# A change to a kernel

A Trainium2 kernel in Tile for eight cores. Each change is traced through the code before it is run; then its result is given, and at the end why.

## The inputs

From the reference program:

~~~python
kernel_name = 'mk_xattn_seq_d2_seqx_r8_6352cd'
~~~

The reference program's inputs, by name, type and shape, before any split over the cores:

~~~text
x: bfloat16 [64, 128, 160]
ctx_2048: bfloat16 [64, 77, 256]
fside_S_0: bfloat16 [128]
L0_xattn_a1_wq: bfloat16 [160, 1280]
L0_xattn_a1_wk: bfloat16 [160, 1280]
L0_xattn_a1_wv: bfloat16 [160, 1280]
L0_xattn_a1_wo: bfloat16 [1280, 160]
L0_xattn_a1_bo: bfloat16 [160]
L0_xattn_a2_wq: bfloat16 [160, 1280]
L0_xattn_a2_wk: bfloat16 [256, 1280]
L0_xattn_a2_wv: bfloat16 [256, 1280]
L0_xattn_a2_wo: bfloat16 [1280, 160]
L0_xattn_a2_bo: bfloat16 [160]
L0_xattn_ff_w1: bfloat16 [160, 1280]
L0_xattn_ff_b1: bfloat16 [1280]
L0_xattn_ff_w2: bfloat16 [640, 160]
L0_xattn_ff_b2: bfloat16 [160]
L0_xattn_ln1_g: bfloat16 [160]
L0_xattn_ln1_b: bfloat16 [160]
L0_xattn_ln2_g: bfloat16 [160]
L0_xattn_ln2_b: bfloat16 [160]
L0_xattn_ln3_g: bfloat16 [160]
L0_xattn_ln3_b: bfloat16 [160]
L1_xattn_W_q: bfloat16 [160, 160]
L1_xattn_W_k: bfloat16 [256, 160]
L1_xattn_W_v: bfloat16 [256, 160]
L1_xattn_W_k_ip: bfloat16 [256, 160]
L1_xattn_W_v_ip: bfloat16 [256, 160]
L1_xattn_W_out: bfloat16 [160, 160]
L1_xattn_b_out: bfloat16 [160]
~~~

## The kernel

This version passes the check below.

~~~python
import numpy as np
import concourse.bass as bass
import concourse.tile as tile
from concourse import mybir
BF = mybir.dt.bfloat16
F32 = mybir.dt.float32
AF = mybir.ActivationFunctionType
OP = mybir.AluOpType
AX = mybir.AxisListType
NB = 8
H = 20
C = 160
T = 77
TT = 73
def input_shard_spec():
    return {
        "x": (("core_a", "core_b", "hbm"), None, None),
        "ctx_2048": (("core_a", "core_b", "hbm"), None, None),
    }
def _consts():
    p = np.arange(128)
    c = np.zeros((128, 352), np.float32)
    for f in range(4):
        c[:, f] = ((p // 8) % 4) == f
    for h in range(H):
        c[:, 4 + h] = (p // 8) == h
        c[:, 24 + h] = (16 + (p % 32) // 8) == h
    col = np.arange(C)
    c[:80, 44:204] = (p[:80, None] // 4) == (col[None, :] // 8)
    c[:, 204:332] = np.eye(128)
    c[:, 332:352] = (p[:, None] % 32) == np.arange(H)[None, :]
    return c
class _Engine:
    def __init__(self, eng, name, sch):
        self.eng, self.name, self.sch = eng, name, sch
    def __getattr__(self, op):
        f = getattr(self.eng, op)
        def call(*a, **kw):
            out = kw.get("out", a[0] if a else None)
            ins = [v for v in list(a[1:]) + list(kw.values()) if hasattr(v, "shape") and hasattr(v, "dtype")]
            self.sch.note(self.name, op, out, ins, kw)
            return f(*a, **kw)
        return call
class _Engines:
    def __init__(self, nc, sch):
        self.nc = nc
        self.tensor = _Engine(nc.tensor, "pe", sch)
        self.vector = _Engine(nc.vector, "v", sch)
        self.scalar = _Engine(nc.scalar, "a", sch)
        self.gpsimd = _Engine(nc.gpsimd, "p", sch)
        self.sync = nc.sync
def _cols(ap):
    n = 1
    for d in ap.shape[1:]:
        n *= d
    return n
class Sched:
    def __init__(self):
        self.free = {"pe": 0.0, "a": 0.0, "v": 0.0, "p": 0.0}
        self.streams = []
        self.t, self.last = 0.0, None
        self.banks, self.bank_free = [], {}
        self.kind = False
        self.filler = None
        self.count = {}
        self.wrote = None
    def hop(self, src, dst):
        if not src or src == dst:
            return 0.0
        return 200.0 if src == "pe" else 230.0 if dst == "pe" else 135.0
    def note(self, eng, op, out, ins, kw):
        n = max([_cols(x) for x in ins + [out]]) if out is not None else 0
        t0 = self.free[eng]
        if self.last != eng:
            t0 = max(t0, self.t + self.hop(self.last, eng))
        if eng == "pe":
            rows = ins[0].shape[0]
            n = _cols(out)
            tick = int(t0 // TICK)
            c = max(26.0, n * 0.513 + 2) if self.count.get(tick - 1, 0) >= 3060 else max(30.0, n * 0.833)
            if kw.get("tile_position") is not None and rows < 128:
                c = (c + (24 if rows == 64 else 36)) * max(rows, 32) / 128.0
            self.count[tick] = self.count.get(tick, 0) + n * rows / 128.0
        elif eng == "a":
            c = 55 + 0.833 * n
            for key in ("bias", "scale"):
                if hasattr(kw.get(key), "shape"):
                    c += 94
        elif eng == "v":
            psum = any(x.dtype == F32 and "bank" in str(x.tensor.name) for x in ins)
            if op == "reciprocal":
                c = 85 + 5.4 * _cols(out)
            elif op in ("tensor_tensor", "tensor_reduce", "scalar_tensor_tensor", "bn_stats", "reduce_sum") or psum:
                c = 65 + 1.04 * n
            else:
                c = 65 + 0.5 * n
        else:
            c = 70 + (1.0 if op in ("tensor_copy", "memset") else 4.3 if op == "tensor_scalar" else 2.05) * n
        self.cost = c
        if eng != "pe" and self.last == eng and any(str(x.tensor.name) == self.wrote for x in ins):
            t0 += 127
        self.wrote = str(out.tensor.name) if out is not None else None
        self.free[eng] = self.t = t0 + c
        self.last = eng
    def spawn(self, gen, rank, at=None):
        e = {"gen": gen, "ready": self.t if at is None else at, "need": 0, "eng": "v", "order": rank, "done": False, "join": [], "last": None}
        self.streams.append(e)
        self.step(e, first=True)
        return e
    def step(self, e, first=False):
        saved = (self.t, self.last)
        self.t, self.last = e["ready"], None if first else e["last"]
        self.t = max(self.t, e.get("start", 0))
        try:
            w = next(e["gen"])
        except StopIteration:
            e["done"] = True
            self.streams.remove(e)
            w = 0
        e["acc"] = max(e.get("acc", 0), self.t)
        e["ready"], e["last"], e["join"] = e["acc"], self.last, []
        if isinstance(w, tuple):
            w, e["ready"] = w
            e["last"] = "pe"
        if isinstance(w, list):
            e["join"], e["need"], e["eng"] = w, 0, "v"
        elif isinstance(w, str) and w[0].isdigit():
            e["need"], e["eng"], e["cons"] = int(w[0]), "pe", "any" if w[1] == "*" else w[1]
        else:
            e["need"], e["eng"] = 0, w or "v"
        if first:
            self.t, self.last = saved
    def at(self, eng):
        return min(self.free["a"], self.free["v"]) if eng == "any" else self.free[eng]
    def start(self, e):
        if any(not j["done"] for j in e["join"]):
            return None
        t = max([e["ready"]] + [j["ready"] for j in e["join"]])
        if e["need"]:
            if len(self.banks) < e["need"]:
                return None
            t = max(t, sorted(self.bank_free[b] for b in self.banks)[e["need"] - 1])
        return t + self.hop(e["last"], e["eng"])
    def run(self):
        while self.streams:
            best = None
            for e in self.streams:
                t = self.start(e)
                if t is None:
                    continue
                k = max(t, self.at(e["eng"]))
                if e["need"]:
                    k = max(k, self.at(e["cons"]) - LEAD)
                key = (k, e["order"])
                if best is None or key < best[0]:
                    best = (key, e, t)
            assert best, "no stream can go on"
            if TRACE is not None:
                e0 = best[1]
                r0 = max([e0["ready"]] + [j["ready"] for j in e0["join"]])
                TRACE.append((best[2], e0["order"], e0["gen"].__name__, e0["eng"], best[2] - r0, max(0, self.at(e0["eng"]) - best[2]), e0["need"], e0["gen"].gi_frame.f_lineno if not e0["gen"].gi_yieldfrom else e0["gen"].gi_yieldfrom.gi_frame.f_lineno))
            _, e, t = best
            if e["eng"] == "pe" and self.filler:
                self.filler(t)
            e["start"] = t - self.hop(e["last"], e["eng"])
            e["ready"] = e["start"]
            self.step(e)
class K:
    def __init__(self, tc, ins, outs, wp, ap, pp):
        self.sch = Sched()
        self.tc, self.nc, self.ins, self.outs = tc, _Engines(tc.nc, self.sch), ins, outs
        self.wp, self.ap_, self.pp = wp, ap, pp
        self.kept, self.bank, self.held = {}, [], {}
        for i in range(8):
            t = pp.tile([128, 512], F32, name="bank%d" % i)
            self.sch.banks.append(i)
            self.sch.bank_free[i] = 0.0
            self.bank.append(t)
    def wt(self, shape, dt, name):
        return self.wp.tile(shape, dt, name=name)
    def lt(self, lane, name, shape, dt):
        key = "%s_%s" % (name, lane)
        if key not in self.kept:
            self.kept[key] = self.ap_.tile(shape, dt, name=key)
        return self.kept[key]
    def sm(self, dt=F32):
        t = min(self.sch.banks, key=lambda b: self.sch.bank_free[b])
        self.sch.banks.remove(t)
        ap = self.bank[t][:]
        if dt != F32:
            ap = ap.bitcast(dt)
        self.held[id(ap)] = (t, ap)
        return ap
    def free(self, *aps):
        for ap in aps:
            t, _ = self.held.pop(id(ap))
            self.sch.banks.append(t)
            self.sch.bank_free[t] = self.sch.t + 100
    def act(self, out, in_, func, **kw):
        kind = func == AF.Gelu
        if kind != self.sch.kind:
            self.sch.kind = kind
            self.sch.free["a"] += 1283
            if not kind:
                self.nc.nc.scalar.preload_act_table_set("natural_log_exp_and_others")
        self.nc.scalar.activation(out, in_, func, **kw)
    def lighter(self, n):
        f, t = self.sch.free, self.sch.t
        return "a" if max(f["a"], t) + 0.833 * n <= max(f["v"], t) + 1.04 * n + BIAS else "v"
    def ev(self, e, out, in_):
        if e == "any":
            e = self.lighter(_cols(out))
        if e == "a":
            self.nc.scalar.activation(out, in_, AF.Copy)
        else:
            self.nc.vector.tensor_copy(out, in_)
    def filler(self, t):
        sch = self.sch
        if not sch.banks:
            return
        t0 = sch.free["pe"]
        n = int((t - t0 - 60) / 275)
        if n <= 0:
            return
        b = min(sch.banks, key=lambda b: sch.bank_free[b])
        if sch.bank_free[b] > t0:
            return
        keep = (sch.t, sch.last)
        sch.t, sch.last = t0, "pe"
        while t - sch.free["pe"] > FILL_GAP:
            tick = int(sch.free["pe"] // TICK)
            have, part = sch.count.get(tick, 0), (sch.free["pe"] / TICK) % 1.0
            if have >= FILL * part:
                sch.free["pe"] = min(t, sch.free["pe"] + 150)
                continue
            self.nc.tensor.matmul(self.bank[b][:], lhsT=self.idt[:], rhs=self.ones[:, 0:512], start=True, stop=True)
        sch.t, sch.last = keep
    def load(self):
        nc, ins = self.nc, self.ins
        S, A, G = nc.sync, nc.scalar, nc.gpsimd
        tab = nc.nc.inline_tensor(_consts(), name="ktab")
        self.cst = self.wt([128, 352], F32, "cst")
        self.x = self.wt([128, NB, C], BF, "xin")
        S.dma_start(out=self.x[:], in_=ins["x"].rearrange("b p f -> p b f"))
        A.dma_start(out=self.cst[:], in_=tab[:, :])
        vec = self.wt([32, 128], BF, "vec")
        nc.vector.memset(vec[:], 0.0)
        names = ["ln1_g", "ln1_b", "ln2_g", "ln2_b", "ln3_g", "ln3_b"]
        for i, n in enumerate(names):
            a = ins["L0_xattn_" + n]
            G.dma_start(out=vec[i:i + 1, :], in_=a[0:128].unsqueeze(0))
            G.dma_start(
                out=vec[6 + i:7 + i, :].rearrange("o (g k) -> o g k", g=4),
                in_=a[128:160].unsqueeze(0).unsqueeze(0).to_broadcast([1, 4, 32]))
        A.dma_start(out=vec[12:22, :], in_=ins["L0_xattn_ff_b1"].rearrange("(c p) -> c p", p=128))
        A.dma_start(out=vec[22:23, :], in_=ins["fside_S_0"].unsqueeze(0))
        def proj(n, q, q2):
            w = ins[n]
            m = self.wt([128, 1280], BF, n + "m")
            t = self.wt([128, 1280], BF, n + "t")
            q.dma_start(out=m[:], in_=w[0:128, :])
            for g in range(4):
                q2.dma_start(out=t[32 * g:32 * g + 32, :], in_=w[128:160, :])
            return m, t
        self.wq1 = proj("L0_xattn_a1_wq", S, A)
        self.wk1 = proj("L0_xattn_a1_wk", S, A)
        self.wv1 = proj("L0_xattn_a1_wv", S, A)
        self.ctx = self.lt("a3", "P", [128, H, 128], BF)[:].rearrange("p h q -> p (h q)")[0:T, 0:NB * 256].rearrange("p (b f) -> p b f", f=256)
        S.dma_start(out=self.ctx, in_=ins["ctx_2048"].rearrange("b t f -> t b f"))
        self.ipc = self.wt([32, 256], BF, "ipc")
        for b in range(NB):
            G.dma_start(out=self.ipc[4 * b:4 * b + 4, :], in_=ins["ctx_2048"][b, TT:T, :])
        def whole(n, k, q, width=C):
            t = self.wt([128, k, width], BF, n + "w")
            q.dma_start(out=t[:], in_=ins[n].rearrange("(c p) n -> p c n", p=128))
            return t
        self.wo1 = whole("L0_xattn_a1_wo", 10, S)
        self.wk2 = whole("L0_xattn_a2_wk", 2, A, 1280)
        self.wv2 = whole("L0_xattn_a2_wv", 2, S, 1280)
        self.wq2 = proj("L0_xattn_a2_wq", A, S)
        self.wo2 = whole("L0_xattn_a2_wo", 10, S)
        self.w1 = proj("L0_xattn_ff_w1", A, S)
        self.w2 = whole("L0_xattn_ff_w2", 5, S)
        self.Wk = whole("L1_xattn_W_k", 2, A)
        self.Wv = whole("L1_xattn_W_v", 2, S)
        self.Wki = whole("L1_xattn_W_k_ip", 2, A)
        self.Wvi = whole("L1_xattn_W_v_ip", 2, S)
        def square(n):
            m = self.wt([128, 256], BF, n + "m")
            t = self.wt([32, 256], BF, n + "t")
            A.dma_start(out=m[:, 0:C], in_=ins[n][0:128, :])
            S.dma_start(out=t[:, 0:C], in_=ins[n][128:160, :])
            for w in (m, t):
                rep = w[:, 128:160].unsqueeze(1)
                nc.gpsimd.tensor_copy(
                    w[:, 160:256].rearrange("p (g k) -> p g k", g=3),
                    rep.to_broadcast([rep.shape[0], 3, 32]))
            return m, t
        self.Wq = square("L1_xattn_W_q")
        self.Wo = square("L1_xattn_W_out")
        self.bias = self.wt([1, 4, C], BF, "bias")
        for i, n in enumerate(["L0_xattn_a1_bo", "L0_xattn_a2_bo", "L0_xattn_ff_b2", "L1_xattn_b_out"]):
            G.dma_start(out=self.bias[:, i, :], in_=ins[n].unsqueeze(0))
        self.idt = self.wt([128, 128], BF, "idt")
        nc.vector.tensor_copy(self.idt[:], self.cst[:, 204:332])
        self.ones = self.wt([128, 512], BF, "ones")
        nc.vector.memset(self.ones[:], 1.0)
        self.bb = self.wt([128, 4, C], F32, "bb")
        for j in range(2):
            ps = self.sm()
            nc.tensor.matmul(ps[:, 0:320], lhsT=self.ones[0:1, 0:128], rhs=self.bias[0:1, 2 * j:2 * j + 2, :].rearrange("o i c -> o (i c)"), start=True, stop=True)
            nc.vector.tensor_copy(self.bb[:, 2 * j:2 * j + 2, :].rearrange("p i c -> p (i c)"), ps[:, 0:320])
            self.free(ps)
        self.cols = self.wt([128, 32], F32, "cols")
        ps = self.sm(BF)
        nc.tensor.transpose(ps[:, 0:32], vec[:, :], self.idt[0:32, 0:32])
        nc.vector.tensor_copy(self.cols[:], ps[:, 0:32])
        self.free(ps)
        self.lnb = self.wt([128, 2], F32, "lnb")
        nc.vector.memset(self.lnb[:, 0:1], 0.5 * 17 * float(np.log(2.0)))
        nc.vector.memset(self.lnb[:, 1:2], 1e-5)
        self.sel = self.wt([128, H, 128], BF, "sel")
        nc.gpsimd.tensor_copy(self.sel[:], self.cst[:, 332:352].unsqueeze(2).to_broadcast([128, H, 128]))
        self.y = self.x
        self.xr = self.wt([128, NB, C], F32, "xr")
    def ctx_all(self):
        nc = self.nc
        self.ctxT = self.wt([128, 2, NB, T], BF, "ctxT")
        for k in range(2):
            for b0 in range(0, NB, 4):
                ps = self.sm(BF)
                for i in range(4):
                    nc.tensor.transpose(ps[:, i * 80:i * 80 + T], self.ctx[:, b0 + i, 128 * k:128 * k + 128], self.idt[0:T, 0:T])
                nc.vector.tensor_copy(
                    self.ctxT[:, k, b0:b0 + 4, :],
                    ps[:, 0:320].rearrange("p (b t) -> p b t", t=80)[:, :, 0:T])
                self.free(ps)
    def ip_all(self):
        nc = self.nc
        sq = self.lt(0, "ipsq", [32, 256], F32)
        ss = self.lt(0, "ipss", [32, 4], F32)
        nc.vector.tensor_tensor(out=sq[:], in0=self.ipc[:], in1=self.ipc[:], op=OP.mult)
        nc.vector.reduce_sum(ss[:, 0:1], sq[:], axis=AX.X)
        self.inv_norm(ss[:, 2:3], ss[:, 0:1], ss[:, 1:2])
        ipn = self.lt(0, "ipn", [32, 256], BF)
        nc.vector.tensor_scalar(out=ipn[:], in0=self.ipc[:], scalar1=ss[:, 2:3], scalar2=None, op0=OP.mult)
        ipT = self.lt(0, "ipT", [128, 2, 32], BF)
        self.ipnT = self.wt([128, 2, 32], BF, "ipnT")
        ps = self.sm(BF)
        for k in range(2):
            nc.tensor.transpose(ps[:, 32 * k:32 * k + 32], self.ipc[:, 128 * k:128 * k + 128], self.idt[0:32, 0:32])
            nc.tensor.transpose(ps[:, 64 + 32 * k:96 + 32 * k], ipn[:, 128 * k:128 * k + 128], self.idt[0:32, 0:32])
        nc.vector.tensor_copy(ipT[:], ps[:, 0:64].rearrange("p (k n) -> p k n", k=2))
        nc.vector.tensor_copy(self.ipnT[:], ps[:, 64:128].rearrange("p (k n) -> p k n", k=2))
        self.free(ps)
        self.kip = self.wt([128, 2, NB, H, 4], BF, "kip")
        for m in range(2):
            ps = self.sm()
            n = 128 if m == 0 else 32
            for k in range(2):
                nc.tensor.matmul(ps[0:n, 0:32], lhsT=self.Wki[:, k, 128 * m:128 * m + n], rhs=ipT[:, k, :], start=(k == 0), stop=(k == 1))
            for b in range(NB):
                nc.vector.tensor_tensor(
                    out=self.kip[0:n, m, b],
                    in0=ps[0:n, 4 * b:4 * b + 4].unsqueeze(1).to_broadcast([n, H, 4]),
                    in1=self.cst[0:n, 4 + 20 * m:24 + 20 * m].unsqueeze(2).to_broadcast([n, H, 4]), op=OP.mult)
            self.free(ps)
        self.vip = self.wt([80, NB, C], BF, "vip")
        ipR = self.lt(0, "O", [128, H, 64], BF)[:].rearrange("p h d -> p (h d)").rearrange("p (k b h n) -> p k b h n", k=2, b=NB, n=4)
        for k in range(2):
            nc.gpsimd.tensor_copy(
                ipR[:, k], ipT[:, k, :].rearrange("p (b n) -> p b n", n=4).unsqueeze(2).to_broadcast([128, NB, H, 4]))
        for b in range(NB):
            ps = self.sm()
            for k in range(2):
                nc.tensor.matmul(ps[0:80, 0:C], lhsT=ipR[:, k, b].rearrange("p h n -> p (h n)"), rhs=self.Wvi[:, k, :], start=(k == 0), stop=(k == 1))
            nc.vector.tensor_tensor(out=self.vip[:, b, :], in0=ps[0:80, 0:C], in1=self.cst[0:80, 44:204], op=OP.mult)
            self.free(ps)
    def inv_norm(self, out, sumsq, tmp):
        nc = self.nc
        nc.vector.tensor_scalar(out=tmp, in0=sumsq, scalar1=1e-24, scalar2=None, op0=OP.max)
        self.act(tmp, tmp, AF.Ln, scale=2.0 ** 17)
        self.act(out, tmp, AF.Exp, scale=-0.5, bias=self.lnb[0:out.shape[0], 0:1])
    def ctx_attn2(self, b, ln):
        nc = self.nc
        kT = self.kT2(ln)
        yield "2*"
        pss = [self.sm(), self.sm()]
        for g in range(2):
            for i in range(5):
                for k in range(2):
                    c = (5 * g + i) * 128
                    nc.tensor.matmul(pss[g][:, i * 80:i * 80 + T], lhsT=self.wk2[:, k, c:c + 128],
                                     rhs=self.ctxT[:, k, b, :], start=(i == 0 and k == 0), stop=(k == 1), skip_group_check=True)
        t = self.sch.t
        for g in range(2):
            yield "any", t
            self.ev("any", kT[:, 5 * g:5 * g + 5, :], pss[g][:, 0:400].rearrange("p (c t) -> p c t", t=80)[:, :, 0:T])
            self.free(pss[g])
        V = self.V(ln)
        yield "3*"
        cs = ((0, 512), (512, 512), (1024, 256))
        pss = [self.sm() for _ in cs]
        for ps, (c, n) in zip(pss, cs):
            for k in range(2):
                nc.tensor.matmul(ps[0:T, 0:n], lhsT=self.ctxT[:, k, b, :], rhs=self.wv2[:, k, c:c + n], start=(k == 0), stop=(k == 1))
        t = self.sch.t
        for j, (ps, (c, n)) in enumerate(zip(pss, cs)):
            yield "any", t
            self.ev("any", V[0:T, c // 64:(c + n) // 64, 0:64], ps[0:T, 0:n].rearrange("p (h d) -> p h d", d=64))
            self.free(ps)
    def V(self, ln):
        return self.lt(ln, "V", [128, H, 65], BF)
    def QK(self, ln):
        return self.lt(ln, "QK", [128, 20, 128], BF)
    def kT2(self, ln):
        return self.QK(ln)[:, 10:20, :].rearrange("p c t -> p (c t)")[:, 0:10 * T].rearrange("p (c t) -> p c t", t=T)
    def ctx_l1(self, b, ln):
        nc = self.nc
        yield "1a"
        ps = self.sm()
        for m in range(2):
            for k in range(2):
                w = self.Wk[:, k, 0:128] if m == 0 else self.Wk[:, k, 128:160]
                n = 128 if m == 0 else 32
                nc.tensor.matmul(ps[0:n, m * 128:m * 128 + TT], lhsT=w, rhs=self.ctxT[:, k, b, 0:TT], start=(k == 0), stop=(k == 1))
        Km, Kt, Vx, M = self.l1_ctx(ln)
        ks = self.lt(ln, "ks", [128, 2, TT], BF)
        yield "a"
        self.ev("a", ks[:, 0, :], ps[:, 0:TT])
        self.ev("a", ks[0:32, 1, :], ps[0:32, 128:128 + TT])
        self.free(ps)
        yield "p"
        for dst, n, m in ((Km, 128, 0), (Kt, 32, 1)):
            nc.gpsimd.tensor_tensor(
                out=dst[0:n], in0=ks[0:n, m, :].unsqueeze(1).to_broadcast([n, 4, TT]),
                in1=self.cst[0:n, 0:4].unsqueeze(2).to_broadcast([n, 4, TT]), op=OP.mult)
        yield "1a"
        ps = self.sm()
        for k in range(2):
            nc.tensor.matmul(ps[0:TT, 0:C], lhsT=self.ctxT[:, k, b, 0:TT], rhs=self.Wv[:, k, :], start=(k == 0), stop=(k == 1))
        for k in range(2):
            nc.tensor.matmul(ps[0:TT, 160:164], lhsT=self.ctxT[:, k, b, 0:TT], rhs=self.ipnT[:, k, 4 * b:4 * b + 4], start=(k == 0), stop=(k == 1))
        for k in range(2):
            nc.tensor.matmul(ps[0:TT, 256:256 + TT], lhsT=self.ctxT[:, k, b, 0:TT], rhs=self.ctxT[:, k, b, 0:TT], start=(k == 0), stop=(k == 1))
        yield "a"
        self.ev("a", Vx[:, :, 0:8], ps[0:TT, 0:C].rearrange("p (h d) -> p h d", d=8))
        self.ev("a", M[:], ps[0:TT, 256:256 + TT])
        yield "v"
        nc.vector.tensor_copy(Vx[:, :, 9:13], ps[0:TT, 160:164].unsqueeze(1).to_broadcast([TT, H, 4]))
        self.free(ps)
    def l1_ctx(self, ln):
        new = "Vx_%s" % ln not in self.kept
        r = (self.lt(ln, "Km", [128, 4, TT], BF), self.lt(ln, "Kt", [32, 4, TT], BF),
             self.lt(ln, "Vx", [TT, H, 13], BF), self.lt(ln, "M", [TT, TT], BF))
        if new:
            self.nc.gpsimd.memset(r[2][:, :, 8:9], 1.0)
        return r
    def ln_T(self, x, li, ln, nT, b):
        nc = self.nc
        yield "v"
        st = self.lt(ln, "st", [128, 6], F32)
        mv = self.lt(ln, "mv", [128, 4], F32)
        nc.vector.bn_stats(out=st[:], in_=x)
        nc.vector.bn_aggr(out=mv[:, 0:2], in_=st[:])
        yield "a"
        self.act(mv[:, 2:3], mv[:, 1:2], AF.Ln, bias=self.lnb[:, 1:2])
        self.act(mv[:, 2:3], mv[:, 2:3], AF.Exp, scale=-0.5)
        yield "p"
        nh = self.lt(ln, "nh", [128, 256], BF)
        nc.gpsimd.tensor_scalar(out=nh[:, 0:C], in0=x, scalar1=mv[:, 0:1], scalar2=mv[:, 2:3], op0=OP.subtract, op1=OP.mult)
        nc.gpsimd.tensor_copy(nh[:, C:256].rearrange("p (g k) -> p g k", g=3), nh[:, 128:160].unsqueeze(1).to_broadcast([128, 3, 32]))
        yield "1v"
        ps = self.sm(BF)
        for m in range(2):
            nc.tensor.transpose(ps[:, m * 128:m * 128 + 128], nh[:, m * 128:m * 128 + 128], self.idt[:])
        yield "v"
        for m in range(2):
            g = 6 * m + 2 * li
            nc.vector.tensor_scalar(out=nT[:, m, :], in0=ps[:, m * 128:m * 128 + 128],
                                    scalar1=self.cols[:, g:g + 1], scalar2=self.cols[:, g + 1:g + 2], op0=OP.mult, op1=OP.add)
        self.free(ps)
        nc.gpsimd.tensor_tensor(out=self.xr[:, b, :], in0=x, in1=self.bb[:, li, :], op=OP.add)
    def proj_T(self, banks, nT, chunks, mains=True, tails=True, n=128):
        nc = self.nc
        if mains:
            for o, cs in zip(banks, chunks):
                for i, (w, c) in enumerate(cs):
                    nc.tensor.matmul(o[:, i * n:i * n + n], lhsT=w[0][:, c:c + 128], rhs=nT[:, 0, :], start=(i == 0), stop=False, skip_group_check=True)
        if tails:
            for i in range(4):
                for j, (o, cs) in enumerate(zip(banks, chunks)):
                    if i < len(cs):
                        w, c = cs[i]
                        g = 32 * (j % 4)
                        nc.tensor.matmul(o[:, i * n:i * n + n], lhsT=w[1][g:g + 32, c:c + 128], rhs=nT[g:g + 32, 1, :], start=False, stop=True,
                                         tile_position=(g, 0), skip_group_check=True)
    def neg_max_T(self, nm, ln):
        nc = self.nc
        yield "1v"
        ps = self.sm(BF)
        for g in range(4):
            nc.tensor.transpose(ps[32 * g:32 * g + 32, 0:128], nm[:, :], self.idt[:], tile_position=(0, 32 * g))
        o = self.lt(ln, "nmT", [128, 128], BF)
        yield "v"
        nc.vector.tensor_copy(o[:], ps[:, 0:128])
        self.free(ps)
        return o
    def nm_tile(self, ln):
        new = "nm_%s" % ln not in self.kept
        nm = self.lt(ln, "nm", [128, 32], BF)
        if new:
            self.nc.gpsimd.memset(nm[:, H:32], 0.0)
        return nm
    def pT_L0(self, qT, kT, nk, ln):
        nc = self.nc
        nm = self.nm_tile(ln)
        wd, per = (128, 4) if nk == 128 else (80, 5)
        for c0 in range(0, 10, per):
            yield "2v"
            n = min(per, 10 - c0)
            pss = [self.sm(), self.sm()]
            for i in range(n):
                for par in range(2):
                    r, c = 64 * par, c0 + i
                    nc.tensor.matmul(pss[par][:, i * wd:i * wd + nk], lhsT=qT[r:r + 64, c, :], rhs=kT[r:r + 64, c, :],
                                     start=True, stop=True, tile_position=(r, 0))
            t0 = self.sch.t
            for par in range(2):
                yield "v", t0
                nc.vector.tensor_reduce(
                    out=nm[:, 2 * c0:2 * c0 + 2 * n].rearrange("p (i j) -> p j i", j=2)[:, par, :],
                    in_=pss[par][:, 0:n * wd].rearrange("p (i k) -> p i k", k=wd)[:, :, 0:nk], axis=AX.X, op=OP.max, negate=True)
                self.free(pss[par])
        nmT = yield from self.neg_max_T(nm, ln)
        P = self.lt(ln, "P", [128, H, 128], BF)
        for ts in ((0, 1), (2,)):
            yield "%da" % (2 * len(ts))
            pss = {t: [self.sm(), self.sm()] for t in ts}
            n = 4 if len(ts) == 2 else 2
            for t in ts:
                for i in range(n):
                    for par in range(2):
                        r, c = 64 * par, 4 * t + i
                        nc.tensor.matmul(pss[t][par][0:nk, i * 128:i * 128 + 128], lhsT=kT[r:r + 64, c, :], rhs=qT[r:r + 64, c, :],
                                         start=(i == 0), stop=False, tile_position=(r, 0), skip_group_check=True)
            for i in range(n):
                for t in ts:
                    for par in range(2):
                        r, h = 64 * par + 32 * (t % 2), 8 * t + 2 * i + par
                        nc.tensor.matmul(pss[t][par][0:nk, i * 128:i * 128 + 128], lhsT=self.sel[r:r + 32, h, 0:nk], rhs=nmT[r:r + 32, :],
                                         start=False, stop=True, tile_position=(r, 0), skip_group_check=True)
            t0 = self.sch.t
            for t in ts:
                for par in range(2):
                    yield "a", t0
                    self.act(P[0:nk, 8 * t + n * par:8 * t + n * par + n, :], pss[t][par][0:nk, 0:n * 128].rearrange("p (i q) -> p i q", q=128), AF.Exp, scale=0.125)
                    self.free(pss[t][par])
        return P
    def slot(self, h):
        return h - h % 8 + (h % 2) * (4 if h < 16 else 2) + (h % 8) // 2
    def attn_out(self, P, nk, wo, ln, b, before=None):
        nc = self.nc
        V = self.V(ln)
        O = self.lt(ln, "O", [128, H, 64], BF)
        rl = self.lt(ln, "rl", [128, H], F32)
        fork = self.sch.t
        for h0, n in ((0, 7), (7, 7), (14, 6)):
            yield "1*", fork
            ps = self.sm()
            for k in range(n):
                h = h0 + k
                nc.tensor.matmul(ps[:, k * 65:k * 65 + 65], lhsT=P[0:nk, self.slot(h), :], rhs=V[0:nk, h, :], start=True, stop=True)
            t = self.sch.t
            if h0 == 14 and before:
                before()
            v = ps[:, 0:65 * n].rearrange("p (h e) -> p h e", e=65)
            rr = rl[:, h0:h0 + n].unsqueeze(2)
            o = O[:, h0:h0 + n, :]
            yield "v", t
            nc.vector.reciprocal(rr, v[:, :, 64:65])
            f = self.sch.free
            if max(f["a"], t) + 0.833 * 64 * n < max(f["v"], t) + 1.04 * 64 * n + BIAS and f["p"] < f["v"] + 2000:
                yield "a", t
                self.ev("a", o, v[:, :, 0:64])
                self.free(ps)
                yield "p", self.sch.t
                nc.gpsimd.tensor_tensor(out=o, in0=o, in1=rr.to_broadcast([128, n, 64]), op=OP.mult)
            else:
                nc.vector.tensor_tensor(out=o, in0=v[:, :, 0:64], in1=rr.to_broadcast([128, n, 64]), op=OP.mult)
                self.free(ps)
        Of = O[:].rearrange("p h d -> p (h d)")
        OT = self.lt(ln, "OT", [128, 10, 128], BF)
        yield "2v"
        pss = []
        for c0, n in ((0, 7), (7, 3)):
            ps = self.sm(BF)
            for c in range(n):
                nc.tensor.transpose(ps[:, c * 128:c * 128 + 128], Of[:, (c0 + c) * 128:(c0 + c) * 128 + 128], self.idt[:])
            pss.append(ps)
        t = self.sch.t
        for ps, (c0, n) in zip(pss, ((0, 7), (7, 3))):
            yield "v", t
            nc.vector.tensor_copy(OT[:, c0:c0 + n, :].rearrange("p c q -> p (c q)"), ps[:, 0:128 * n])
            self.free(ps)
        yield "1v"
        ps = self.sm()
        for c in range(10):
            nc.tensor.matmul(ps[:, 0:C], lhsT=OT[:, c, :], rhs=wo[:, c, :], start=(c == 0), stop=(c == 9))
        yield "v"
        nc.vector.tensor_tensor(out=self.xr[:, b, :], in0=ps[:, 0:C], in1=self.xr[:, b, :], op=OP.add)
        self.free(ps)
    def attn(self, b, ln, nT3):
        nc = self.nc
        new = "V_%s" % ln not in self.kept
        V, QK = self.V(ln), self.QK(ln)
        if new:
            nc.gpsimd.memset(V[:, :, 64:65], 1.0)
        nT = self.lt(ln, "nT", [128, 2, 128], BF)
        yield from self.ln_T(self.x[:, b, :], 0, ln, nT, b)
        cs = [(self.wq1 if c < 10 else self.wk1, (c % 10) * 128) for c in range(20)]
        yield "4*"
        pss = [self.sm() for _ in range(4)]
        self.proj_T(pss, nT, [cs[4 * j:4 * j + 4] for j in range(4)])
        t = self.sch.t
        for j in range(4):
            yield "any", t
            self.ev("any", QK[:, 4 * j:4 * j + 4, :].rearrange("p c q -> p (c q)"), pss[j])
            self.free(pss[j])
        yield "4*"
        pss = [self.sm() for _ in range(4)]
        self.proj_T(pss[0:1], nT, [cs[16:20]], tails=False)
        vt = [(pss[1][:, 0:256], 1024, 256), (pss[2], 0, 512), (pss[3], 512, 512)]
        for o, c, n in vt:
            nc.tensor.matmul(o, lhsT=nT[:, 0, :], rhs=self.wv1[0][:, c:c + n], start=True, stop=False, skip_group_check=True)
        for g, (o, c, n) in enumerate(vt):
            r = 32 * g + 32
            nc.tensor.matmul(o, lhsT=nT[r:r + 32, 1, :], rhs=self.wv1[1][r:r + 32, c:c + n], start=False, stop=True, tile_position=(r, 0), skip_group_check=True)
        self.proj_T(pss[0:1], nT, [cs[16:20]], mains=False)
        t = self.sch.t
        yield "any", t
        self.ev("any", QK[:, 16:20, :].rearrange("p c q -> p (c q)"), pss[0])
        self.free(pss[0])
        for g, (o, c, n) in enumerate(vt):
            yield "any", t
            self.ev("any", V[:, c // 64:(c + n) // 64, 0:64], o.rearrange("p (h d) -> p h d", d=64))
            self.free(pss[g + 1])
        P = yield from self.pT_L0(QK[:, 0:10, :], QK[:, 10:20, :], 128, ln)
        ctx = []
        yield from self.attn_out(P, 128, self.wo1, ln, b, lambda: ctx.append(self.sch.spawn(self.ctx_attn2(b, ln), b)))
        yield from self.ln_T(self.xr[:, b, :], 1, ln, nT, b)
        cs = [(self.wq2, c * 128) for c in range(10)]
        yield "3*"
        pss = [self.sm() for _ in range(3)]
        self.proj_T(pss, nT, [cs[0:4], cs[4:8], cs[8:10]])
        t = self.sch.t
        for j in range(3):
            n = min(4, 10 - 4 * j)
            yield "any", t
            self.ev("any", QK[:, 4 * j:4 * j + n, :].rearrange("p c q -> p (c q)"), pss[j][:, 0:128 * n])
            self.free(pss[j])
        yield ctx
        P = yield from self.pT_L0(QK[:, 0:10, :], self.kT2(ln), T, ln)
        yield from self.attn_out(P, T, self.wo2, ln, b)
        yield from self.ln_T(self.xr[:, b, :], 2, ln, nT3, b)
    def ff(self, bs, nT):
        nc = self.nc
        N = 128 * len(bs)
        per = 512 // N
        gT = self.lt("f", "gT", [128, 5, 128 * GROUP], BF)[:, :, 0:N]
        hT = self.lt("f", "hT", [128, 5, 128 * GROUP], BF)[:, :, 0:N]
        cs = [(self.w1, c * 128) for c in range(10)]
        nb = -(-5 // per)
        yield "%da" % nb
        pss = [self.sm() for _ in range(nb)]
        self.proj_T(pss, nT, [cs[5 + per * j:min(10, 5 + per * j + per)] for j in range(nb)], n=N)
        yield "a"
        for c in range(5):
            self.act(gT[:, c, :], pss[c // per][:, (c % per) * N:(c % per) * N + N], AF.Gelu, bias=self.cols[:, 17 + c:18 + c])
        self.free(*pss)
        yield "%dv" % nb
        pss = [self.sm() for _ in range(nb)]
        self.proj_T(pss, nT, [cs[per * j:min(5, per * j + per)] for j in range(nb)], n=N)
        for c in range(5):
            yield "v"
            nc.vector.scalar_tensor_tensor(out=hT[:, c, :], in0=pss[c // per][:, (c % per) * N:(c % per) * N + N], scalar=self.cols[:, 12 + c:13 + c],
                                           in1=gT[:, c, :], op0=OP.add, op1=OP.mult)
            if c == 4 or (c + 1) % per == 0:
                self.free(pss[c // per])
        for i, b in enumerate(bs):
            yield "1v"
            ps = self.sm()
            for c in range(5):
                nc.tensor.matmul(ps[:, 0:C], lhsT=hT[:, c, i * 128:i * 128 + 128], rhs=self.w2[:, c, :], start=(c == 0), stop=(c == 4))
            yield "v"
            nc.vector.tensor_tensor(out=self.xr[:, b, :], in0=ps[:, 0:C], in1=self.xr[:, b, :], op=OP.add)
            self.free(ps)
            self.ready_l1(b)
    def l1(self, b, ln):
        nc = self.nc
        ctx = self.sch.spawn(self.ctx_l1(b, ln), b)
        Km, Kt, Vx, M = self.l1_ctx(ln)
        kip = [self.kip[:, 0, b].rearrange("p h n -> p (h n)"), self.kip[0:32, 1, b].rearrange("p h n -> p (h n)")]
        vip = self.vip[:, b, :]
        x = self.xr[:, b, :]
        sc = 8.0 ** -0.5
        yield "p"
        xb = self.lt(ln, "xb", [128, C], BF)
        nc.gpsimd.tensor_copy(xb[:], x)
        nc.gpsimd.tensor_tensor(out=x, in0=x, in1=self.bb[:, 3, :], op=OP.add)
        xT = yield from self.transpose160(xb, "xT", ln)
        yield "1*"
        ps = self.sm()
        for m in range(2):
            o = ps[:, m * 128:m * 128 + 128]
            nc.tensor.matmul(o, lhsT=self.Wq[0][:, m * 128:m * 128 + 128], rhs=xT[:, 0, :], start=True, stop=False)
            nc.tensor.matmul(o, lhsT=self.Wq[1][:, m * 128:m * 128 + 128], rhs=xT[0:32, 1, :], start=False, stop=True)
        yield "any"
        qT = self.lt(ln, "qT", [128, 2, 128], BF)
        self.ev("any", qT[:].rearrange("p m q -> p (m q)"), ps[:, 0:256])
        self.free(ps)
        yield [ctx]
        nm = self.nm_tile(ln)
        gr = [(32 * (j % 4), j // 4, (Km, Kt)[j // 4]) for j in range(5)]
        yield "5v"
        pss = []
        for r, m, kk in gr:
            ps = self.sm()
            nc.tensor.matmul(ps[:, 0:4 * TT], lhsT=qT[r:r + 32, m, :], rhs=kk[r:r + 32].rearrange("p f t -> p (f t)"),
                             start=True, stop=True, tile_position=(r, 0))
            pss.append(ps)
        t = self.sch.t
        for j, ps in enumerate(pss):
            yield "v", t
            nc.vector.tensor_reduce(out=nm[:, 4 * j:4 * j + 4],
                                    in_=ps[:, 0:4 * TT].rearrange("p (f t) -> p f t", f=4), axis=AX.X, op=OP.max, negate=True)
            self.free(ps)
        nmT = yield from self.neg_max_T(nm, ln)
        P = self.lt(ln, "P1", [TT, 5, 512], BF)
        for js in ((0, 1, 2, 3), (4,)):
            yield "%da" % len(js)
            pss = {j: self.sm() for j in js}
            for f in range(4):
                for j in js:
                    r, m, kk = gr[j]
                    nc.tensor.matmul(pss[j][0:TT, f * 128:f * 128 + 128], lhsT=kk[r:r + 32, f, :], rhs=qT[r:r + 32, m, :],
                                     start=(f == 0), stop=False, tile_position=(r, 0), skip_group_check=True)
            for f in range(4):
                for j in js:
                    r, m, kk = gr[j]
                    nc.tensor.matmul(pss[j][0:TT, f * 128:f * 128 + 128], lhsT=self.sel[r:r + 32, 4 * j + f, 0:TT], rhs=nmT[r:r + 32, :],
                                     start=False, stop=True, tile_position=(r, 0), skip_group_check=True)
            t = self.sch.t
            for j in js:
                yield "a", t
                self.act(P[:, j, :], pss[j][0:TT, :], AF.Exp, scale=sc)
                self.free(pss[j])
        pv = self.lt(ln, "pv", [128, H, 13], F32)
        for js in ((0, 1, 2), (3, 4)):
            yield "4v" if js[0] == 0 else "2v"
            if js[0] == 0:
                pp = self.sm()
                for h in range(H):
                    nc.tensor.matmul(pp[:, h * 13:h * 13 + 13], lhsT=P[:, h // 4, (h % 4) * 128:(h % 4) * 128 + 128], rhs=Vx[:, h, :], start=True, stop=True)
            pss = [self.sm() for _ in js]
            for j, ps in zip(js, pss):
                nc.tensor.matmul(ps[0:TT, :], lhsT=M[:, :], rhs=P[:, j, :], start=True, stop=True)
            t = self.sch.t
            if js[0] == 0:
                yield "any", t
                self.ev("any", pv[:].rearrange("p h e -> p (h e)"), pp[:, 0:260])
                self.free(pp)
            for j, ps in zip(js, pss):
                yield "v", t
                nc.vector.tensor_tensor(out=P[:, j, :], in0=ps[0:TT, :], in1=P[:, j, :], op=OP.mult)
                self.free(ps)
        w = self.lt(ln, "w", [128, 8, H], F32)
        zs = self.lt(ln, "zs", [128, 100], F32)
        yield "1v"
        ps = self.sm()
        nc.tensor.matmul(ps[:, 20:100], lhsT=qT[:, 0, :], rhs=kip[0], start=True, stop=False)
        nc.tensor.matmul(ps[:, 20:100], lhsT=qT[0:32, 1, :], rhs=kip[1], start=False, stop=True)
        for h in range(H):
            nc.tensor.matmul(ps[:, h:1 + h], lhsT=P[:, h // 4, (h % 4) * 128:(h % 4) * 128 + 128], rhs=self.ones[0:TT, 0:1], start=True, stop=True)
        yield "v"
        nc.vector.tensor_copy(zs[:], ps[:, 0:100])
        self.free(ps)
        txt = self.lt(ln, "txt", [128, C], F32)
        nc.vector.reciprocal(w[:, 0, :].unsqueeze(2), pv[:, :, 8:9])
        nc.vector.tensor_tensor(out=w[:, 1, :], in0=zs[:, 0:20], in1=w[:, 0, :], op=OP.mult)
        nc.vector.tensor_tensor(out=w[:, 1, :], in0=w[:, 1, :], in1=w[:, 0, :], op=OP.mult)
        nc.vector.tensor_scalar(out=w[:, 1, :], in0=w[:, 1, :], scalar1=1e-24, scalar2=None, op0=OP.max)
        nc.gpsimd.tensor_tensor(out=txt[:].rearrange("p (h d) -> p h d", d=8), in0=pv[:, :, 0:8],
                                in1=w[:, 0, :].unsqueeze(2).to_broadcast([128, H, 8]), op=OP.mult)
        self.sch.last, self.sch.t = "v", self.sch.free["v"]
        yield "a"
        self.act(w[:, 1, :], w[:, 1, :], AF.Ln, scale=2.0 ** 17)
        self.act(w[:, 2, :], w[:, 1, :], AF.Exp, scale=-0.5, bias=self.lnb[:, 0:1])
        yield "v"
        nc.vector.tensor_tensor(out=w[:, 3, :], in0=w[:, 2, :], in1=w[:, 0, :], op=OP.mult)
        fu = self.lt(ln, "fu", [128, H, 4], F32)
        nc.vector.tensor_tensor(out=fu[:], in0=pv[:, :, 9:13], in1=w[:, 3, :].unsqueeze(2).to_broadcast([128, H, 4]), op=OP.mult)
        nc.vector.scalar_tensor_tensor(out=fu[:], in0=fu[:], scalar=0.5 / sc, in1=zs[:, 20:100].rearrange("p (h n) -> p h n", n=4), op0=OP.mult, op1=OP.add)
        nc.vector.tensor_reduce(out=w[:, 4, :], in_=fu[:], axis=AX.X, op=OP.max)
        nc.vector.tensor_tensor(out=fu[:], in0=fu[:], in1=w[:, 4, :].unsqueeze(2).to_broadcast([128, H, 4]), op=OP.subtract)
        yield "a"
        self.act(fu[:], fu[:], AF.Exp, scale=sc)
        yield "v"
        nc.vector.reduce_sum(w[:, 5, :], fu[:], axis=AX.X)
        nc.vector.reciprocal(w[:, 6, :], w[:, 5, :])
        nc.vector.tensor_scalar(out=w[:, 7, :], in0=w[:, 6, :], scalar1=self.cols[:, 22:23], scalar2=None, op0=OP.mult)
        pip = self.lt(ln, "pip", [128, 80], BF)
        nc.vector.tensor_tensor(out=pip[:].rearrange("p (h n) -> p h n", n=4), in0=fu[:], in1=w[:, 7, :].unsqueeze(2).to_broadcast([128, H, 4]), op=OP.mult)
        yield "1v"
        ps = self.sm(BF)
        nc.tensor.transpose(ps[0:80, 0:128], pip[:], self.idt[:])
        yield "v"
        pT = self.lt(ln, "pT", [80, 128], BF)
        nc.vector.tensor_copy(pT[:], ps[0:80, 0:128])
        self.free(ps)
        yield "1v"
        ps = self.sm()
        nc.tensor.matmul(ps[:, 0:C], lhsT=pT[:], rhs=vip, start=True, stop=True)
        yield "v"
        cb = self.lt(ln, "cb", [128, C], BF)
        nc.vector.tensor_tensor(out=cb[:], in0=ps[:, 0:C], in1=txt[:], op=OP.add)
        self.free(ps)
        cT = yield from self.transpose160(cb, "cT", ln)
        yield "1v"
        ps = self.sm()
        nc.tensor.matmul(ps[:, 0:C], lhsT=cT[:, 0, :], rhs=self.Wo[0][:, 0:C], start=True, stop=False)
        nc.tensor.matmul(ps[:, 0:C], lhsT=cT[0:32, 1, :], rhs=self.Wo[1][:, 0:C], start=False, stop=True)
        yield "v"
        nc.vector.tensor_tensor(out=self.y[:, b, :], in0=ps[:, 0:C], in1=x, op=OP.add)
        self.free(ps)
    def transpose160(self, t, tag, ln):
        nc = self.nc
        yield "1v"
        ps = self.sm(BF)
        nc.tensor.transpose(ps[:, 0:128], t[:, 0:128], self.idt[:])
        nc.tensor.transpose(ps[0:32, 128:256], t[:, 128:160], self.idt[:])
        o = self.lt(ln, tag, [128, 2, 128], BF)
        yield "v"
        nc.vector.tensor_copy(o[:, 0, :], ps[:, 0:128])
        nc.vector.tensor_copy(o[0:32, 1, :], ps[0:32, 128:256])
        self.free(ps)
        return o
    def all(self):
        sch = self.sch
        groups = [list(range(g, min(g + GROUP, NB))) for g in range(0, NB, GROUP)]
        todo = list(range(NB))
        lanes = ["a%d" % i for i in range(ATTN_LANES)]
        l1_lanes = ["l%d" % i for i in range(L1_LANES)]
        l1_todo = []
        left = [len(g) for g in groups]
        def one(b, ln):
            g = b // GROUP
            nT = self.lt(g % 2, "nTf", [128, 2, 128 * GROUP], BF)
            i = b - groups[g][0]
            yield from self.attn(b, ln, nT[:, :, 128 * i:128 * i + 128])
            left[g] -= 1
            lanes.append(ln)
            go()
            if not left[g]:
                sch.spawn(self.ff(groups[g], nT[:, :, 0:128 * len(groups[g])]), groups[g][0])
        def last(b, ln):
            yield from self.l1(b, ln)
            l1_lanes.append(ln)
            go()
        def go():
            while todo and lanes:
                b = todo.pop(0)
                sch.spawn(one(b, lanes.pop(0)), b)
            while l1_todo and l1_lanes:
                b = l1_todo.pop(0)
                sch.spawn(last(b, l1_lanes.pop(0)), b)
        def ready(b):
            l1_todo.append(b)
            go()
        self.ready_l1 = ready
        go()
        sch.filler = self.filler
        sch.run()
        print('model', sch.free)
TRACE = None
TICK = 3413.3
FILL = 3400
FILL_GAP = 330
LEAD = 700
BIAS = 500
GROUP = 3
ATTN_LANES = 4
L1_LANES = 3
def kernel(tc, ins, outs):
    nc = tc.nc
    with tc.tile_pool(name="w", bufs=1) as wp:
      with tc.tile_pool(name="a", bufs=1) as ap, tc.tile_pool(name="ps", bufs=1, space=bass.MemoryType.PSUM) as pp:
        ins = {n: v[tuple(slice(None) for _ in v.shape)] for n, v in ins.items()}
        k = K(tc, ins, outs, wp, ap, pp)
        nc.scalar.preload_act_table_set("natural_log_exp_and_others")
        k.load()
        k.ctx_all()
        k.ip_all()
        with tc.manual_schedule(engines={mybir.EngineType.PE, mybir.EngineType.Activation, mybir.EngineType.DVE, mybir.EngineType.Pool}):
            k.all()
      with tc.tile_pool(name="e", bufs=1) as ep:
        every = ep.tile([128, 8, NB * C], BF, name="every")
        mine = k.y[:].rearrange("p b f -> p (b f)")
        with tc.collective(replica_groups=[list(range(8))], shared_outs=[every[:]], sems=1) as cc:
            (recv,) = cc.sems
            cc.remote_dma_broadcast_einops(every[:], mine, remote_sem=recv, repeat="R p f -> S p R f")
            cc.wait_inc(recv, 16, acquire=[every[:]])
        for r in range(8):
            (nc.sync if r % 2 else nc.scalar).dma_start(
                out=outs[0][8 * r:8 * r + 8].rearrange("b p f -> p b f"),
                in_=every[:, r, :].rearrange("p (b f) -> p b f", f=C))
~~~

## The check

Each version is built for the chip and then run in the instruction-level simulator with its race detector on. The run must end, and the outputs must be finite and agree with the reference within bounds. A version can fail by a data race, a semaphore race, a deadlock, NaN or inf, wrong values, a read of memory that it has not written, or a refusal by the build. The simulator fills memory that was never written with NaN and refuses most reads of bytes that still belong to an earlier tile. Tile gives a tile its slot at its first write; tiles of one tag take their slots in the order in which the code first writes them, while other ready work may be reordered; a deadlock over slots is found when the kernel is built.

## Change 1, to the kernel above

~~~diff
--- before.py
+++ after.py
@@ -173,8 +173,8 @@
         self.kept, self.bank, self.held = {}, [], {}
         for i in range(8):
             t = pp.tile([128, 512], F32, name="bank%d" % i)
-            self.sch.banks.append(i)
-            self.sch.bank_free[i] = 0.0
+            self.sch.banks += [i, i + 8]
+            self.sch.bank_free[i] = self.sch.bank_free[i + 8] = 0.0
             self.bank.append(t)
     def wt(self, shape, dt, name):
         return self.wp.tile(shape, dt, name=name)
@@ -186,7 +186,7 @@
     def sm(self, dt=F32):
         t = min(self.sch.banks, key=lambda b: self.sch.bank_free[b])
         self.sch.banks.remove(t)
-        ap = self.bank[t][:]
+        ap = self.bank[t % 8][:]
         if dt != F32:
             ap = ap.bitcast(dt)
         self.held[id(ap)] = (t, ap)
@@ -233,7 +233,7 @@
             if have >= FILL * part:
                 sch.free["pe"] = min(t, sch.free["pe"] + 150)
                 continue
-            self.nc.tensor.matmul(self.bank[b][:], lhsT=self.idt[:], rhs=self.ones[:, 0:512], start=True, stop=True)
+            self.nc.tensor.matmul(self.bank[b % 8][:], lhsT=self.idt[:], rhs=self.ones[:, 0:512], start=True, stop=True)
         sch.t, sch.last = keep
     def load(self):
         nc, ins = self.nc, self.ins
~~~

### Trace

1. The diff, hunk by hunk.
   - `K.__init__`: `sch.banks` now holds sixteen ids, in the order 0, 8, 1, 9, ... 7, 15. `bank_free` has sixteen entries. `self.bank` still holds eight tiles of [128, 512] F32, 2 KiB per partition, which is one PSUM bank each.
   - `sm`: the AP handed out is `self.bank[t % 8][:]`, so ids i and i+8 name the same bytes.
   - `filler`: its matmul goes to `self.bank[b % 8]`.

2. Space and bookkeeping. No tile is added, so PSUM stays at 8 × 2 KiB. `held[id(ap)] = (t, ap)` stores the AP itself, so its id cannot be reused while it is held. `free` gives back the virtual id t, and `bank_free` has a key for it. No index leaves its range: `b % 8` covers 0 to 7. This part closes.

3. Can `start` stall? It needs `len(self.banks) >= e["need"]`. The largest need is 5 and there are sixteen ids, so the model gets looser. The slots of `bank0`..`bank7` are never rotated, as `bufs=1` goes with eight distinct names. Instructions are emitted in Python order, and reads follow writes in that order. No cycle over slots appears.

4. Are the preparation phases harmed? `load` takes and frees one bank three times, `ctx_all` four times, and `ip_all` 1 + 2 + 8 = 11 times. That is 18 takes, and never two held at once. `min` over `bank_free` picks the sixteen zero entries first: 0, 8, 1, 9, ..., 7, 15, then 0 and 8 again, since model time only rises here. Each PSUM result is evacuated before `free`. The aliases do no damage yet.

5. Which ids come next, in `all`? The oldest are now 1, 9, 2, 10, 3, 11, 4, 12, and so on. The first lanes each take one id at `yield "1v"` in `ln_T`. Newly freed ids get a later `bank_free`, so they go behind the untouched ones. Then `attn` runs `pss = [self.sm() for _ in range(4)]`. If four ids have gone, it receives 3, 11, 4, 12: physical banks 3, 3, 4, 4. If three have gone, it receives 10, 3, 11, 4: banks 2, 3, 3, 4. Any four consecutive entries of that sequence contain a pair i, i+8. So two of the four live outputs share a bank whichever number of lanes came first.

6. What do the matmuls do there? In `proj_T`, the mains of the first sharing output write `o[:, i * n:i * n + n]` for i = 0..3. The second sharing output then writes the same 512 columns, with `start=(i == 0)`. The PSUM page of the Trainium skill says that `first_mm` clears the bits of the whole bank over the written quadrants, and the next writes overwrite. The first projection's sums are lost. After that, both copies by `self.ev("any", ...)` read one block for two different sets of weight columns. The values are wrong with certainty.

7. Is it also unordered? The tails run `for i`, then `for j`, with `g = 32 * (j % 4)` and `tile_position=(g, 0)`. With banks 3, 3, 4, 4, the instructions for j = 0 (rows 0..31) and j = 1 (rows 32..63) are neighbours on PE. They write the same columns of bank 3. With banks 2, 3, 3, 4, it is j = 1 and j = 2. TensorE runs different row groups concurrently. The PSUM page of the Trainium skill says that different row tiles may not access one bank at the same time, and that software has to keep them apart. Queue order between two PE instructions does not give that across row tiles, and no semaphore lies between them. Before the change each j had a physical bank of its own. This is a PSUM bank conflict.

8. Remaining places, briefly. In `pT_L0`, `pss = [self.sm(), self.sm()]` with rows 0 and 64 can meet the same way, as can `l1` with its five groups. `filler` can choose a free id whose twin is held and write all 512 columns over live data. A bf16 transpose overwritten by an fp32 matmul, or a softmax with a wrong maximum, could also give NaN later. All of these lie behind the first projection or need a particular schedule.

9. Weighing. The aliasing is certain, and it spoils the first `proj_T` of the first lane. The first thing met there is two adjacent row-tiled matmuls in one bank with nothing ordering them, which a race detector can report while the kernel runs. Wrong values would follow from the same lines if the conflict went unreported; NaN ranks third. The forecast is a PSUM bank conflict at the tails of the first query/key projection.

Verdict before the run: it fails with a data race (chance of passing: 2 in 100).

### Result

The version failed with a data race.

~~~text
concourse.bass_interp.WorkerRaceCondition: Worker process crashed during simulation: 1 (exit code 1), 2 (exit code 1), 3 (exit code 1), 4 (exit code 1), 5 (exit code 1), 6 (exit code 1), 7 (exit code 1), 8 (exit code 1)
Worker 1 raised bass_rust.PsumBankConflict: PSUM bank conflict (core 0): PE WRITE(bank2_105) and the earlier PE WRITE(bank2_105) both use PSUM bank 2, partitions 0-31, and nothing orders them: the earlier instruction is PE instruction #140 and engine PE is only synchronized with PE instructions through #92. PSUM collision: two Tensor Engine matmuls from different row tiles (stationary operands at SBUF partitions 0 and 32, tiling mode 32x128) write the same PSUM bank quadrant (partitions 0-127 and 0-127) without ordering. The PE array runs different row tiles of one tiling mode concurrently; on [cut]
Prior Instruction I-405 :  PE Matmult out=[dt.float32@bank2_105_set:[[512, 128], [1, 128]]] in=[dt.bfloat16@nT_a0_324_set+128:[[256, 32], [1, 128]], dt.bfloat16@L0_xattn_a1_wqt_133_set:[[1280, 32], [1, 128]]] start_tensor_calc=False stop_tensor_calc=True tile_size=(32, 128) tile_position=(0, 0) ldweights=False  layer=timed_kernel
Current Instruction I-406 :  PE Matmult out=[dt.float32@bank2_105_set:[[512, 128], [1, 128]]] in=[dt.bfloat16@nT_a0_324_set+8320:[[256, 32], [1, 128]], dt.bfloat16@L0_xattn_a1_wqt_133_set+41472:[[1280, 32], [1, 128]]] start_tensor_calc=False stop_tensor_calc=True tile_size=(32, 128) tile_position=(32, 0) ldweights=False  layer=timed_kernel
Prior Instruction Traceback:
File "kernel.py", line 905, in kernel
k.all()
File "kernel.py", line 883, in all
sch.run()
File "kernel.py", line 167, in run
self.step(e)
File "kernel.py", line 115, in step
w = next(e
~~~

## Why change 1 failed

Another version passed the same check. Against the failing version:

~~~diff
--- before.py
+++ after.py
@@ -67,7 +67,7 @@
     def hop(self, src, dst):
         if not src or src == dst:
             return 0.0
-        return 200.0 if src == "pe" else 230.0 if dst == "pe" else 135.0
+        return 0.0 if src == "pe" else 230.0 if dst == "pe" else 135.0
     def note(self, eng, op, out, ins, kw):
         n = max([_cols(x) for x in ins + [out]]) if out is not None else 0
         t0 = self.free[eng]
@@ -173,8 +173,8 @@
         self.kept, self.bank, self.held = {}, [], {}
         for i in range(8):
             t = pp.tile([128, 512], F32, name="bank%d" % i)
-            self.sch.banks += [i, i + 8]
-            self.sch.bank_free[i] = self.sch.bank_free[i + 8] = 0.0
+            self.sch.banks.append(i)
+            self.sch.bank_free[i] = 0.0
             self.bank.append(t)
     def wt(self, shape, dt, name):
         return self.wp.tile(shape, dt, name=name)
@@ -186,7 +186,7 @@
     def sm(self, dt=F32):
         t = min(self.sch.banks, key=lambda b: self.sch.bank_free[b])
         self.sch.banks.remove(t)
-        ap = self.bank[t % 8][:]
+        ap = self.bank[t][:]
         if dt != F32:
             ap = ap.bitcast(dt)
         self.held[id(ap)] = (t, ap)
@@ -233,7 +233,7 @@
             if have >= FILL * part:
                 sch.free["pe"] = min(t, sch.free["pe"] + 150)
                 continue
-            self.nc.tensor.matmul(self.bank[b % 8][:], lhsT=self.idt[:], rhs=self.ones[:, 0:512], start=True, stop=True)
+            self.nc.tensor.matmul(self.bank[b][:], lhsT=self.idt[:], rhs=self.ones[:, 0:512], start=True, stop=True)
         sch.t, sch.last = keep
     def load(self):
         nc, ins = self.nc, self.ins
~~~

The change lists each PSUM bank twice: `self.sch.banks += [i, i + 8]`, while `sm` hands out `self.bank[t % 8][:]`. Preparation makes 18 takes (3 + 4 + 11), so the oldest free ids are then 1, 9, 2, 10, 3, 11. Bank 2 with j = 0 and j = 1 means that ids 1 and 9 had likely gone to two `ln_T` transposes, and that `attn` received 2, 10, 3, 11: banks 2, 2, 3, 3.

In the tail loop of `proj_T`, `g = 32 * (j % 4)` puts j = 0 on rows 0 and j = 1 on rows 32. I-405 and I-406 are that pair at i = 0, with positions (0, 0) and (32, 0), both writing 128 columns of bank2_105 with no semaphore between them. The deciding rule is in the message and on the PSUM page: different row tiles of one tiling mode may not write one bank × quadrant unordered.

Returning to one id per bank, `self.sch.banks.append(i)` with `self.bank[t][:]`, cures it: outputs held together again have separate banks, which is what protected the same loop in the passing kernel. The passing version also lowers the cost after PE in `hop` from 200.0 to 0.0, which changes the model's times; the kernel at the top passes with 200.0 and one id per bank, so the ids alone decide.

A chip would be harmed too. The PSUM page measures a collision error for such writes at four or more columns. The shared bank also destroys the first output's sums (not run on a chip).

The trace in hindsight. Step 5 decided it, with the allocation order and the pair i, i+8 in any four consecutive ids; step 7 added the row tiles. The recount gives 18 takes, a largest need of 5 and no double holding during preparation. Step 5 worked cases with four and three ids gone; the message fits two gone, which its "whichever number of lanes came first" covers. The result settles that the detector stops at the first tails, before any value is compared. The wrong values of step 6 were not compared, and the later meetings of step 8 (`pT_L0`, `l1`, `filler`) were not run in the failing version. The passing version has none of them, because its ids name distinct banks.

To carry over. When a change gives two allocator ids to one PSUM bank, list the ids that one multi-bank request receives, and check whether matmuls of different row tiles then write the same bank with nothing ordering them.
